# A change to a kernel

A Trainium2 kernel in raw Bass. Each change is traced through the code before it is run; then its result is given, and at the end why.

## The inputs

From the reference program:

~~~python
kernel_name = 'mk_gnn_ffn_d1_gnn_r32_0107b0'
~~~

The reference program's inputs, by name, type and shape:

~~~text
x: float32 [625, 256]
src: int32 [20000]
dst: int32 [20000]
L0_gnn_W0: float32 [512, 256]
L0_gnn_b0: float32 [256]
L0_gnn_W1: float32 [512, 256]
L0_gnn_b1: float32 [256]
L0_gnn_W2: float32 [512, 256]
L0_gnn_b2: float32 [256]
L0_gnn_Wf: float32 [1024, 256]
L0_gnn_bf: float32 [256]
L0_ffn_Wg: float32 [256, 8]
L0_ffn_bg: float32 [8]
L0_ffn_W1: float32 [8, 256, 512]
L0_ffn_b1: float32 [8, 512]
L0_ffn_W2: float32 [8, 512, 256]
L0_ffn_b2: float32 [8, 256]
~~~

## The kernel

This version passes the check below. Parts that the changes do not touch are left out, as marked.

~~~python
import concourse.bass as bass
from concourse import mybir
from contextlib import ExitStack
import numpy as np
NODES = 625
EDGES = 20000
D = 256
LEVELS = 3
EXPERTS = 8
HID = 512
EPS = 1e-5
P = 128
NT = -(-NODES // P)
NPAD = NT * P
LAST = NODES - (NT - 1) * P
KC = D // P
HC = HID // P
EP = 125
ET = EDGES // EP
# ... lines 20 to 31 stand in the diff
SLOT_TILES = MAX_TILES + AHEAD
def build(nc, x, src, dst, W, B, Wf, bf, Wg, bg, W1, b1, W2, b2, out):
    f32, f32r = mybir.dt.float32, mybir.dt.float32r
    bf16, i32, i16, u32 = mybir.dt.bfloat16, mybir.dt.int32, mybir.dt.int16, mybir.dt.uint32
    ALU = mybir.AluOpType
    ACT = mybir.ActivationFunctionType
    AX = mybir.AxisListType
    ds = bass.ds
    ys_dram = nc.dram_tensor("ys_rows", [MAX_TILES * P, D], f32, kind="Internal").ap()
    ctx = ExitStack()
    with ctx:
        def sb(name, shape, dt, scope=ctx):
            return scope.enter_context(nc.sbuf_tensor(name, shape, dt))
        def sem(name):
            return ctx.enter_context(nc.semaphore(name))
# ... lines 47 to 52 left out
        ident = sb("ident", [P, P], f32)
        ones_rowf = sb("ones_rowf", [1, P], f32)
        ones_sq = sb("ones_sq", [P, P], f32r)
# ... lines 56 to 62 left out
        newton = sb("newton", [P, NT], f32)
        iota_lo = sb("iota_lo", [P, P], i16)
        gnn = ExitStack()
# ... lines 66 to 84 stand in the diff
        ys_hi = sb("ys_hi", [P, NT, 2 * D], f32r, gnn)
        ys_lo = sb("ys_lo", [P, NT, 2 * D], f32r, gnn)
# ... lines 87 to 111 stand in the diff
        b2_bc = sb("b2_bc", [P, EXPERTS, D], f32, ffn)
        x2 = sb("x2", [P, NT, D], f32, ffn)
        x2_hi = sb("x2_hi", [P, NT, D], f32r, ffn)
        x2_lo = sb("x2_lo", [P, NT, D], f32r, ffn)
        x2_t = sb("x2_t", [P, KC, NPAD], f32, ffn)
# ... lines 117 to 148 left out
        y_back = sb("y_back", [P, NT, 2, D], f32, ffn)
        ffn.close()
        bank = [ctx.enter_context(nc.psum_tensor(f"bank{i}", [P, 512], f32)) for i in range(2)]
        cnt_ps = ctx.enter_context(nc.psum_tensor("cnt_ps", [P, 1024], f32))
        bank += [cnt_ps[:, 0:512], cnt_ps[:, 512:1024]]
        bank += [ctx.enter_context(nc.psum_tensor("bank4", [P, 512], f32))]
        g_ps = [ctx.enter_context(nc.psum_tensor(f"g_ps{i}", [P, 512], f32)) for i in range(3)]
# ... lines 156 to 161 stand in the diff
        ffn_w_in = sem("ffn_w_in")
        ffn_b_in = sem("ffn_b_in")
        consts = sem("consts")
        x_zeroed = sem("x_zeroed")
        pool_chain = sem("pool_chain")
        w_split = sem("w_split")
        b_split = sem("b_split")
# ... lines 169 to 181 stand in the diff
        xn_t_done = sem("xn_t_done")
# ... lines 183 to 194 stand in the diff
        ys_hi_done = sem("ys_hi_done")
        ys_ready = sem("ys_ready")
        z_done = sem("z_done")
# ... lines 198 to 221 left out
        out_stored = sem("out_stored")
        block = ctx.enter_context(nc.Block())
        x_rows = x[0:(NT - 1) * P, :].rearrange("(t p) d -> p t d", p=P)
# ... lines 225 to 242 stand in the diff
            for i, b in enumerate(B + [bf]):
                sp.dma_start(b_rows[i:i + 1, :], b.unsqueeze(0)).then_inc(small_in, 16)
            for l in range(LEVELS + 1):
                if l:
                    sp.wait_ge(w_split, l)
                if l < LEVELS:
                    sp.dma_start(w_stage[:, 0:2, :, :],
                                 W[l].rearrange("(h k p) d -> p h k d", h=2, k=KC)).then_inc(w_in[l], 16)
                sp.dma_start(w_stage[:, 2, :, :],
                             Wf[l * D:(l + 1) * D, :].rearrange("(k p) d -> p k d", k=KC)).then_inc(w_in[l], 16)
            sp.dma_start(wg_sb[:], Wg.rearrange("(k p) e -> p k e", k=KC)).then_inc(ffn_w_in, 16)
            sp.dma_start(bg_row[:], bg.unsqueeze(0)).then_inc(ffn_w_in, 16)
            for e in range(EXPERTS):
                sp.dma_start(w1_sb[:, e, :, :], W1[e].rearrange("(k p) h -> p k h", k=KC)).then_inc(ffn_w_in, 16)
                sp.dma_start(w2_sb[:, e, :, :], W2[e].rearrange("(k p) d -> p k d", k=HC)).then_inc(ffn_w_in, 16)
# ... lines 258 to 260 left out
            sp.wait_ge(x1_ready, NT)
            for e in range(EXPERTS):
                sp.dma_start(b1_bc[:, e, :], b1[e].partition_broadcast(P)).then_inc(ffn_b_in, 16)
            sp.dma_start(b2_bc[:], b2.rearrange("e d -> (e d)").partition_broadcast(P)
                         .rearrange("p (e d) -> p e d", e=EXPERTS)).then_inc(ffn_b_in, 16)
            sp.wait_ge(route_ready, 1)
            tiles = sp.value_load(owner_i[0:1, SLOT_TILES:SLOT_TILES + 1], min_val=MIN_TILES, max_val=MAX_TILES)
            sp.wait_ge(rows_filled, 16)
            with sp.Fori(0, tiles) as s:
                sp.wait_ge(y_ready, s + 1)
                sp.dma_start(ys_dram[ds(s * P, P), :], y_sb[:, ds(s, 1), :]).then_inc(y_stored, 16)
            for t in range(NT):
                rows = P if t < NT - 1 else LAST
                sp.wait_ge(out_ready, t + 1)
                sp.dma_start(out[t * P:t * P + rows, :], x1_sb[0:rows, t, :]).then_inc(out_stored, 16)
            sp.wait_ge(out_stored, 16 * NT)
        @block.gpsimd
        def _(pool):
            n = [0]
            def chain(ins):
                n[0] += 1
                ins.then_inc(pool_chain, 1)
                pool.wait_ge(pool_chain, n[0])
            pool.memset(x_sb[:, NT - 1, :], 0.0).then_inc(x_zeroed, 1)
            chain(pool.memset(ident[:], 0.0))
            pool.affine_select(out=ident[:], in_=ident[:], compare_op=ALU.not_equal, fill=1.0, base=0,
# ... lines 287 to 308 stand in the diff
            pool.wait_ge(small_in, 16 * (LEVELS + 1))
            chain(pool.tensor_copy(b_hi[:], b_rows[:]))
            pool.tensor_tensor(b_lo[:], b_rows[:], b_hi[:].bitcast(f32), ALU.subtract).then_inc(b_split, 1)
            def split_weights(l):
                r = l % 2
                pool.wait_ge(w_in[l], 32 if l < LEVELS else 16)
                if l >= 2:
# ... lines 316 to 323 stand in the diff
                pool.wait_ge(pool_chain, n[0])
                for i, part in parts:
                    pool.tensor_tensor(w_lo[:, r, :, i * D:(i + 1) * D], part,
                                       w_hi[:, r, :, i * D:(i + 1) * D].bitcast(f32), ALU.subtract)\
                        .then_inc(pool_chain, 1)
# ... lines 329 to 344 stand in the diff
                      allow_small_or_imprecise_dtypes=True).then_inc(ffn_consts, 1)
            pool.iota(node_id[:], pattern=[[P, NT]], base=0, channel_multiplier=1,
                      allow_small_or_imprecise_dtypes=True).then_inc(ffn_consts, 1)
            pool.iota(iota_s[:], pattern=[[1, SLOT_TILES], [0, EXPERTS]], base=0, channel_multiplier=0,
                      allow_small_or_imprecise_dtypes=True).then_inc(ffn_consts, 1)
            pool.memset(zeros_e[:], 0.0).then_inc(ffn_consts, 1)
            pool.iota(iota_slot[:], pattern=[[P, SLOT_TILES], [1, P]], base=0, channel_multiplier=0,
                      allow_small_or_imprecise_dtypes=True).then_inc(ffn_consts, 1)
# ... lines 353 to 355 left out
            pool.sem_inc(rows_stored, 1)
# ... lines 357 to 365 left out
        def _(act):
            act.wait_ge(var_ready, 1)
            act.activation(std[:], var_eps[:], ACT.Sqrt).then_inc(std_ready, 1)
            for i, (h, c) in enumerate(Z_OUT):
                act.wait_ge(ht_f_done, i + 1)
                a, b = HALVES[h]
                act.copy(ht_hi[:, c, a:b], ht_f[:, c, a:b]).then_inc(ht_hi_done, 1)
            def ys_upper(l, t):
# ... lines 374 to 392 stand in the diff
                        ys_upper(l, t)
                for i, (h, c) in enumerate(Z_OUT):
                    act.wait_ge(ht_f_done, 4 * (l + 1) + i + 1)
                    a, b = HALVES[h]
                    act.copy(ht_hi[:, c, a:b], ht_f[:, c, a:b]).then_inc(ht_hi_done, 1)
            act.wait_ge(var_ready, 2)
            act.activation(std[:], var_eps[:], ACT.Sqrt).then_inc(std_ready, 1)
            for i in range(KC * NT):
                pass
            for s in range(2):
                act.wait_ge(gathered, s + 1)
                if s:
                    act.wait_ge(up_done, s)
                act.copy(xt[:], gather_ps()).then_inc(xt_ready, 1)
# ... lines 407 to 410 left out
            tiles = act.value_load(owner_i[0:1, SLOT_TILES:SLOT_TILES + 1], min_val=MIN_TILES, max_val=MAX_TILES)
            with act.Fori(0, tiles) as s:
# ... lines 413 to 416 left out
                act.copy(xt[:], gather_ps()).then_inc(xt_ready, 1)
        @block.vector
        def _(dve):
            n = [0]
            def chain(ins):
                n[0] += 1
                ins.then_inc(vec, 1)
                dve.wait_ge(vec, n[0])
            def layer_norm_stats(tile_of, round_):
# ... lines 426 to 431 left out
                dve.tensor_scalar(var_eps[:], mv[:, :, 1], EPS, None, ALU.add).then_inc(var_ready, 1)
# ... lines 433 to 435 left out
                chain(dve.tensor_tensor(newton[:], newton[:], var_eps[:], ALU.mult))
                chain(dve.tensor_scalar(newton[:], newton[:], -0.5, 1.5, ALU.mult, ALU.add))
                chain(dve.tensor_tensor(rstd[:], rstd[:], newton[:], ALU.mult))
            dve.wait_ge(edges_in, 32)
            dve.tensor_single_scalar(hi_nat[:], src_nat[:], 7, ALU.arith_shift_right).then_inc(vec, 1)
            chain_after = dve.tensor_single_scalar(lo_nat[:], src_nat[:], P - 1, ALU.bitwise_and)
            n[0] += 1
            chain(chain_after)
# ... lines 444 to 486 stand in the diff
                dve.tensor_scalar(xn[:, t, :], x_sb[:, t, :], mv[:, t, 0:1], rstd[:, t:t + 1],
                                  ALU.subtract, ALU.mult).then_inc(xn_ready, 1)
            def ht_lower(i):
                h, c = Z_OUT[i % 4]
                a, b = HALVES[h]
                dve.wait_ge(ht_hi_done, i + 1)
                dve.tensor_tensor(ht_lo[:, c, a:b], ht_f[:, c, a:b], ht_hi[:, c, a:b].bitcast(f32),
                                  ALU.subtract).then_inc(ht_ready, 1)
            def ys_lower(l, t):
                k = l * NT + t
                dve.wait_ge(ys_hi_done, k + 1)
                dve.tensor_tensor(ys_lo[:, t, :], bank[ys_bank(l, t)][:, :], ys_hi[:, t, :].bitcast(f32),
                                  ALU.subtract).then_inc(ys_ready, 1)
            for i, (h, c) in enumerate(Z_OUT):
                dve.wait_ge(xn_t_done, i + 1)
                a, b = HALVES[h]
# ... lines 503 to 537 stand in the diff
                        ys_lower(l, t)
                for i, (h, c) in enumerate(Z_OUT):
                    a, b = HALVES[h]
                    dve.wait_ge(z_done, 4 * l + i + 1)
                    dve.scalar_tensor_tensor(ht_f[:, c, a:b], bank[i][:, 0:b - a], 0.0, rdeg[:, a:b],
                                             ALU.max, ALU.mult).then_inc(ht_f_done, 1)
                    ht_lower(4 * (l + 1) + i)
            dve.wait_ge(g_done, 1)
            for t in range(NT):
                dve.tensor_tensor(x1_sb[:, t, :], g_tile(t), x_sb[:, t, :], ALU.add).then_inc(x1_ready, 1)
            dve.wait_ge(x1_ready, NT)
            layer_norm_stats(lambda t: x1_sb[:, t, :], 2)
            for t in range(NT):
                dve.tensor_scalar(x2[:, t, :], x1_sb[:, t, :], mv[:, t, 0:1], rstd[:, t:t + 1],
                                  ALU.subtract, ALU.mult).then_inc(x2_ready, 1)
# ... lines 553 to 555 left out
            for i in range(NT):
                dve.wait_ge(x2_t_ps, i + 1)
                dve.tensor_copy(x2_t[:, :, i * P:(i + 1) * P],
                                bank[i % 2][:, 0:D].rearrange("p (k s) -> p k s", k=KC)).then_inc(x2_t_ready, 1)
# ... lines 560 to 570 left out
            for k in range(2):
                last = dve.tensor_tensor(pick[:, k, :, :], iota_e[:], best_f[:, :, k:k + 1].broadcast_to((P, NT, EXPERTS)),
# ... lines 573 to 615 left out
            for k in range(2):
                last = dve.tensor_tensor(slot_pick[:, k, :, :], pick[:, k, :, :], slot[:], ALU.mult)
# ... lines 618 to 627 left out
            with dve.Fori(0, tiles) as s:
                dve.wait_ge(t_done, s + 1)
                dve.tensor_copy(h_t[:], bank[2].rearrange("p (k s) -> p k s", k=HC)).then_inc(h_t_ready, 1)
# ... lines 631 to 646 left out
        def _(pe):
            def exact3(out_, lhs, rhs, first, last):
                (lh, ll), (rh, rl) = lhs, rhs
                pe.matmul(out_, lh, rh, start=first, stop=False, skip_group_check=True)
                pe.matmul(out_, lh, rl, start=False, stop=False, skip_group_check=True)
                return pe.matmul(out_, ll, rh, start=False, stop=last, skip_group_check=True)
            pe.wait_ge(consts, 1)
            pe.wait_ge(edge_nat_done, 2)
            for a in range(2):
                for j in range(EH):
# ... lines 657 to 673 stand in the diff
                last.then_inc(xn_t_done, 1)
            def ys_product(l, t):
                r, cols, o = l % 2, slice(t * P, (t + 1) * P), bank[ys_bank(l, t)]
                for k in range(KC):
                    exact3(o[:, :], (ht_hi[:, k, cols], ht_lo[:, k, cols]),
                           (w_hi[:, r, k, 0:2 * D], w_lo[:, r, k, 0:2 * D]), k == 0, False)
                pe.matmul(o[:, D:2 * D], row_pick[:, l, :], b_hi[:], start=False, stop=False,
                          skip_group_check=True)
                pe.matmul(o[:, D:2 * D], row_pick[:, l, :], b_lo[:], start=False, stop=True,
                          skip_group_check=True).then_inc(ys_done, 1)
            def g_product(l, t):
                r, cols = l % 2, slice(t * P, (t + 1) * P)
                for k in range(KC):
                    last = exact3(g_tile(t), (ht_hi[:, k, cols], ht_lo[:, k, cols]),
                                  (w_hi[:, r, k, 2 * D:], w_lo[:, r, k, 2 * D:]), False,
                                  l == LEVELS and k == KC - 1)
                return last
            pe.wait_ge(b_split, 2)
            for t in range(NT):
                pe.matmul(g_tile(t), row_pick[:, LEVELS, :], b_hi[:], start=t % 2 == 0, stop=False,
# ... lines 694 to 738 stand in the diff
                    for t in range(NT):
                        pe.wait_ge(ht_ready, 4 * l + (2 if t < 3 else 4))
# ... lines 741 to 764 stand in the diff
                last = g_product(LEVELS, t)
            last.then_inc(g_done, 1)
# ... lines 767 to 774 left out
            for t in range(NT):
                pe.wait_ge(x2_t_ready, t + 1)
                o = bank[4][:, t * EXPERTS:(t + 1) * EXPERTS]
                for k in range(KC):
                    pe.matmul(o, x2_t[:, k, t * P:(t + 1) * P], wg_sb[:, k, :], start=k == 0, stop=False,
                              skip_group_check=True)
# ... lines 781 to 787 left out
            def gather(s):
                pe.wait_ge(hot_ready, s + 1)
                for k in range(KC):
                    o = bank[0][:, k * P:(k + 1) * P]
                    for t in range(NT):
                        pe.matmul(o, x2_hi[:, t, k * P:(k + 1) * P], hot_slot[:, t, :], start=t == 0, stop=False,
                                  skip_group_check=True)
# ... lines 795 to 841 left out
~~~

## The check

Each version is built for the chip and then run in the instruction-level simulator with its race detector on. The run must end, and the outputs must be finite and agree with the reference within bounds. A version can fail by a data race, a semaphore race, a deadlock, NaN or inf, wrong values, a read of memory that it has not written, or a refusal by the build. The simulator fills memory that was never written with NaN and refuses most reads of bytes that still belong to an earlier tile.

## Change 1, to the kernel above

~~~diff
--- before.py
+++ after.py
@@ -20,12 +20,17 @@
 EH = 2
 EQ = ET // EH
 assert EP * ET == EDGES and EQ * EH == ET and EQ <= P
-WD = 32
-NW = NPAD // WD
-GROUPS = NT
-WPG = NW // GROUPS
-SHIFT = ET
-RING = 8
+CT = 5
+CHUNKS = ET // CT
+UNROLL = 4
+TURNS = CHUNKS // UNROLL
+WD = 48
+AW = NPAD + WD
+MAX_PASSES = -(-NODES // WD)
+KEY = 1024
+EXACT = 4096
+COVER = EXACT // (CT * EP)
+SEGMENTS = 4
 MAX_TILES = (2 * NODES + EXPERTS * (P - 1)) // P
 MIN_TILES = -(-2 * NODES // P)
 AHEAD = 3
@@ -66,19 +71,15 @@
         w_stage = sb("w_stage", [P, 3, KC, D], f32, gnn)
         w_hi = sb("w_hi", [P, 2, KC, 3 * D], f32r, gnn)
         w_lo = sb("w_lo", [P, 2, KC, 3 * D], f32r, gnn)
-        w_diff = sb("w_diff", [P, KC, D], f32, gnn)
         b_rows = sb("b_rows", [LEVELS + 1, D], f32, gnn)
         b_hi = sb("b_hi", [LEVELS + 1, D], f32r, gnn)
         b_lo = sb("b_lo", [LEVELS + 1, D], f32r, gnn)
         row_pick = sb("row_pick", [LEVELS + 1, LEVELS + 1, P], f32r, gnn)
-        a_f = sb("a_f", [P, NT, P], f32, gnn)
-        a_hi = sb("a_hi", [P, NT, NPAD], f32r, gnn)
-        a_lo = sb("a_lo", [P, NT, NPAD], f32r, gnn)
-        deg = sb("deg", [P, P], f32, gnn)
+        a_f = sb("a_f", [P, NT, AW], f32, gnn)
+        a_hi = sb("a_hi", [P, NT, AW], f32r, gnn)
         rdeg = sb("rdeg", [P, NPAD], f32, gnn)
-        dg_f = sb("dg_f", [P, P], f32, gnn)
+        dg_f = sb("dg_f", [P, NT, P], f32, gnn)
         dg_hi = sb("dg_hi", [P, NT, P], f32r, gnn)
-        dg_lo = sb("dg_lo", [P, NT, P], f32r, gnn)
         ht_f = sb("ht_f", [P, KC, NPAD], f32, gnn)
         ht_hi = sb("ht_hi", [P, KC, NPAD], f32r, gnn)
         ht_lo = sb("ht_lo", [P, KC, NPAD], f32r, gnn)
@@ -87,25 +88,28 @@
         xn = x1_sb
         src_nat = sb("src_nat", [EQ, EH, EP], i32, gnn)
         dst_nat = sb("dst_nat", [EQ, EH, EP], i32, gnn)
+        dst_chunk = sb("dst_chunk", [CHUNKS, CT * EP], i32, gnn)
         hi_nat = sb("hi_nat", [EQ, EH, EP], i32, gnn)
         lo_nat = sb("lo_nat", [EQ, EH, EP], i32, gnn)
         edge_nat = sb("edge_nat", [EQ, 2, EH, EP], f32, gnn)
-        edge_col = sb("edge_col", [EP, 2, ET], f32, gnn)
-        span = sb("span", [EQ, 2, EH], f32, gnn)
-        tile_id = sb("tile_id", [EQ, 2, EH], f32, gnn)
-        win_lo = sb("win_lo", [EQ, EH, NW], f32, gnn)
-        touch_a = sb("touch_a", [EQ, EH, NW], f32, gnn)
-        touch = sb("touch", [EQ, EH, NW], f32, gnn)
-        reach = sb("reach", [EQ, 2, EH, NW], f32, gnn)
-        reach_col = sb("reach_col", [2 * EH * NW, 1], f32, gnn)
-        reach_row = sb("reach_row", [1, 2, EH, NW], f32, gnn)
-        range_row = sb("range_row", [1, 4, NW], f32, gnn)
-        zero_row = sb("zero_row", [1, NW], f32, gnn)
-        range_i = sb("range_i", [1, 3, NW], i32, gnn)
-        iota_key = sb("iota_key", [P, NT, NPAD], i16, gnn)
-        hot_lo = sb("hot_lo", [EP, RING, P], bf16, gnn)
-        hot_key = sb("hot_key", [EP, RING, NT, WD], bf16, gnn)
-        zeros_bf = sb("zeros_bf", [1, NT * WD], bf16, gnn)
+        edge_key = sb("edge_key", [EP, ET], f32, gnn)
+        edge_rel = sb("edge_rel", [EP, 2, ET], f32, gnn)
+        edge_turn = sb("edge_turn", [EP, 2, UNROLL * CT], f32, gnn)
+        span = sb("span", [CHUNKS, 2], f32, gnn)
+        span_diag = sb("span_diag", [CHUNKS, 2, CHUNKS], f32, gnn)
+        span_bc = sb("span_bc", [P, 2, CHUNKS], f32, gnn)
+        width = sb("width", [1, CHUNKS], f32, gnn)
+        widest = sb("widest", [1, 1], f32, gnn)
+        steps = sb("steps", [1, MAX_PASSES], f32, gnn)
+        needed = sb("needed", [1, MAX_PASSES], f32, gnn)
+        covers = sb("covers", [CHUNKS, CHUNKS], f32, gnn)
+        cover_row = sb("cover_row", [1, 2], f32, gnn)
+        meta = sb("meta", [1, 2], f32, gnn)
+        meta_i = sb("meta_i", [1, 2], i32, gnn)
+        base_i = sb("base_i", [1, CHUNKS], i32, gnn)
+        iota_key = sb("iota_key", [P, NT, WD], i16, gnn)
+        hot_lo = sb("hot_lo", [EP, UNROLL * CT, P], bf16, gnn)
+        hot_key = sb("hot_key", [EP, UNROLL * CT, NT, WD], bf16, gnn)
         gnn.close()
         ffn = ExitStack()
         b1_bc = sb("b1_bc", [P, EXPERTS, HID], f32, ffn)
@@ -156,6 +160,7 @@
         def g_tile(t):
             return g_ps[t // 2][:, (t % 2) * D:(t % 2) * D + D]
         edges_in = sem("edges_in")
+        chunks_in = sem("chunks_in")
         x_in = sem("x_in")
         small_in = sem("small_in")
         w_in = [sem(f"w_in{l}") for l in range(LEVELS + 1)]
@@ -169,13 +174,16 @@
         ffn_consts = sem("ffn_consts")
         vec = sem("vec")
         edge_nat_done = sem("edge_nat_done")
-        reach_done = sem("reach_done")
+        span_ready = sem("span_ready")
+        span_ps = sem("span_ps")
+        covers_ready = sem("covers_ready")
+        covers_ps = sem("covers_ps")
         edge_t_done = sem("edge_t_done")
         edge_col_done = sem("edge_col_done")
-        reach_t_done = sem("reach_t_done")
-        reach_col_done = sem("reach_col_done")
-        reach_row_ps = sem("reach_row_ps")
-        ranges_ready = sem("ranges_ready")
+        base_ready = sem("base_ready")
+        a_zeroed = sem("a_zeroed")
+        window_moved = sem("window_moved")
+        pass_begun = sem("pass_begun")
         var_ready = sem("var_ready")
         std_ready = sem("std_ready")
         xn_ready = sem("xn_ready")
@@ -183,12 +191,12 @@
         ht_hi_done = sem("ht_hi_done")
         ht_f_done = sem("ht_f_done")
         ht_ready = sem("ht_ready")
-        pair_ready = sem("pair_ready")
-        pair_free = sem("pair_free")
-        window_done = sem("window_done")
-        window_free = sem("window_free")
-        a_hi_done = sem("a_hi_done")
-        a_lo_done = sem("a_lo_done")
+        turn_ready = sem("turn_ready")
+        hot_chunk = sem("hot_chunk")
+        chunk_free = sem("chunk_free")
+        chunk_done = sem("chunk_done")
+        a_written = sem("a_written")
+        a_complete = sem("a_complete")
         cnt_done = sem("cnt_done")
         dg_done = sem("dg_done")
         ys_done = sem("ys_done")
@@ -225,18 +233,19 @@
         HALVES = [(0, 3 * P), (3 * P, NPAD)]
         Z_OUT = [(h, c) for h in range(2) for c in range(KC)]
         def ys_bank(l, t):
-            return 4 if l == 0 or t % 2 == 0 else 0
+            return (4, 2, 3)[t % 3] if l == 0 else (4, 0)[t % 2]
+        SEG_TILES = [[0, 1], [2, 3], [4], []]
         def gather_ps():
             return bank[0][:, 0:D].rearrange("p (k s) -> p k s", k=KC)
-        def load_range(eng, w):
-            first = eng.value_load(range_i[0:1, 0, ds(w, 1)], min_val=0, max_val=ET - 1)
-            end = eng.value_load(range_i[0:1, 1, ds(w, 1)], min_val=1, max_val=ET)
-            shift = eng.value_load(range_i[0:1, 2, ds(w, 1)], min_val=1, max_val=SHIFT + NW * ET)
-            return first, end, shift
+        def passes(eng):
+            return eng.value_load(meta_i[0:1, 0:1], min_val=1, max_val=MAX_PASSES)
+        def window_start(eng, c):
+            return eng.value_load(base_i[0:1, ds(c, 1)], min_val=0, max_val=NPAD)
         @block.sync
         def _(sp):
             sp.dma_start(dst_nat[:], dst.rearrange("(j q e) -> q j e", j=EH, e=EP)).then_inc(edges_in, 16)
             sp.dma_start(src_nat[:], src.rearrange("(j q e) -> q j e", j=EH, e=EP)).then_inc(edges_in, 16)
+            sp.dma_start(dst_chunk[:], dst.rearrange("(c e) -> c e", c=CHUNKS)).then_inc(chunks_in, 16)
             sp.wait_ge(x_zeroed, 1)
             sp.dma_start(x_sb[:, 0:NT - 1, :], x_rows).then_inc(x_in, 16)
             sp.dma_start(x_sb[0:LAST, NT - 1, :], x[(NT - 1) * P:NODES, :]).then_inc(x_in, 16)
@@ -287,22 +296,18 @@
                                pattern=[[-1, P]], channel_multiplier=1).then_inc(consts, 1)
             pool.iota(iota_lo[:], pattern=[[1, P]], base=0, channel_multiplier=0,
                       allow_small_or_imprecise_dtypes=True).then_inc(consts, 1)
-            pool.iota(win_lo[:], pattern=[[0, EH], [WD, NW]], base=0, channel_multiplier=0,
+            pool.iota(iota_key[:], pattern=[[KEY, NT], [1, WD]], base=0, channel_multiplier=0,
                       allow_small_or_imprecise_dtypes=True).then_inc(consts, 1)
-            pool.iota(tile_id[:, 0, :], pattern=[[EQ, EH]], base=1, channel_multiplier=1,
+            pool.iota(steps[:], pattern=[[WD, MAX_PASSES]], base=0, channel_multiplier=0,
                       allow_small_or_imprecise_dtypes=True).then_inc(consts, 1)
-            pool.iota(tile_id[:, 1, :], pattern=[[-EQ, EH]], base=ET, channel_multiplier=-1,
-                      allow_small_or_imprecise_dtypes=True).then_inc(consts, 1)
-            pool.iota(iota_key[:], pattern=[[NPAD, NT], [1, NPAD]], base=0, channel_multiplier=0,
-                      allow_small_or_imprecise_dtypes=True).then_inc(consts, 1)
-            pool.memset(zeros_bf[:], 0.0).then_inc(consts, 1)
-            pool.memset(zero_row[:], 0.0).then_inc(consts, 1)
             pool.memset(ones_rowf[:], 1.0).then_inc(consts, 1)
             pool.memset(ones_sq[:].bitcast(f32), 1.0).then_inc(consts, 1)
             pool.memset(ones_bf[:], 1.0).then_inc(consts, 1)
             chain(pool.memset(tri_bf[:], 0.0))
             pool.affine_select(out=tri_bf[:], in_=tri_bf[:], compare_op=ALU.is_ge, fill=1.0, base=0,
                                pattern=[[-1, P]], channel_multiplier=1).then_inc(consts, 1)
+            pool.memset(a_f[:], 0.0).then_inc(a_zeroed, 1)
+            pool.memset(a_hi[:].bitcast(f32), 0.0).then_inc(a_zeroed, 1)
             pool.wait_ge(consts, 1)
             pool.tensor_copy(row_pick[:], ident[0:LEVELS + 1, 0:LEVELS + 1].unsqueeze(2)
                              .broadcast_to((LEVELS + 1, LEVELS + 1, P))).then_inc(b_split, 1)
@@ -316,8 +321,8 @@
                     pool.wait_ge(z_done if l - 2 < LEVELS else g_done, 4 * (l - 1))
                 parts = [(2, w_stage[:, 2, :, :])]
                 if l < LEVELS:
-                    chain(pool.tensor_tensor(w_diff[:], w_stage[:, 0, :, :], w_stage[:, 1, :, :], ALU.subtract))
-                    parts = [(0, w_stage[:, 1, :, :]), (1, w_diff[:]), (2, w_stage[:, 2, :, :])]
+                    chain(pool.tensor_tensor(w_stage[:, 0, :, :], w_stage[:, 0, :, :], w_stage[:, 1, :, :], ALU.subtract))
+                    parts = [(0, w_stage[:, 1, :, :]), (1, w_stage[:, 0, :, :]), (2, w_stage[:, 2, :, :])]
                 for i, part in parts:
                     pool.tensor_copy(w_hi[:, r, :, i * D:(i + 1) * D], part).then_inc(pool_chain, 1)
                     n[0] += 1
@@ -329,16 +334,7 @@
                     n[0] += 1
                 pool.wait_ge(pool_chain, n[0])
                 pool.sem_inc(w_split, 1)
-            def split_group(g):
-                pool.wait_ge(a_hi_done, WPG * (g + 1))
-                pool.tensor_tensor(a_lo[:, :, g * P:(g + 1) * P], a_f[:],
-                                   a_hi[:, :, g * P:(g + 1) * P].bitcast(f32), ALU.subtract).then_inc(a_lo_done, 1)
-            split_weights(0)
-            for g in range(GROUPS):
-                split_group(g)
-                if g == 0:
-                    split_weights(1)
-            for l in range(2, LEVELS + 1):
+            for l in range(LEVELS + 1):
                 split_weights(l)
             pool.wait_ge(x1_ready, NT)
             pool.iota(iota_e[:], pattern=[[0, NT], [1, EXPERTS]], base=0, channel_multiplier=0,
@@ -374,19 +370,30 @@
                 n = l * NT + t
                 act.wait_ge(ys_done, n + 1)
                 act.copy(ys_hi[:, t, :], bank[ys_bank(l, t)][:, :]).then_inc(ys_hi_done, 1)
-            act.sem_inc(window_free, 2)
-            for g in range(GROUPS):
-                if g >= 1:
-                    act.wait_ge(a_lo_done, g)
-                with act.Fori(0, WPG // 2) as i:
-                    for half in range(2):
-                        act.wait_ge(window_done, i * 2 + (g * WPG + half + 1))
-                        pane = bank[half][:, 0:NT * WD].rearrange("p (n w) -> p n w", n=NT)
-                        act.copy(a_f[:, :, ds(i * (2 * WD) + half * WD, WD)], pane)
-                        act.copy(a_hi[:, :, ds(i * (2 * WD) + (g * P + half * WD), WD)], pane)\
-                            .then_inc(a_hi_done, 1)
-                        act.drain().then_inc(window_free, 1)
-                ys_upper(0, g)
+            def write_turn(turn, g):
+                for c in range(UNROLL):
+                    pane = bank[c % 2][:, 0:NT * WD].rearrange("p (n w) -> p n w", n=NT)
+                    start = window_start(act, g * UNROLL + c)
+                    act.wait_ge(chunk_done, turn * UNROLL + (c + 1))
+                    act.copy(a_f[:, :, ds(start, WD)], pane).then_inc(a_written, 1)
+                    act.copy(a_hi[:, :, ds(start, WD)], pane)
+            act.wait_ge(a_zeroed, 2)
+            act.wait_ge(base_ready, 1)
+            act.sem_inc(a_written, 1)
+            for i in range(SEGMENTS):
+                with act.Fori(i * TURNS // SEGMENTS, (i + 1) * TURNS // SEGMENTS) as g:
+                    write_turn(g, g)
+                if i:
+                    for t in SEG_TILES[i - 1]:
+                        ys_upper(0, t)
+            n_passes = passes(act)
+            with act.If(n_passes > 1):
+                with act.Fori(1, n_passes) as v:
+                    act.wait_ge(base_ready, v + 1)
+                    act.sem_inc(pass_begun, 1)
+                    with act.Fori(0, TURNS) as g:
+                        write_turn(v * TURNS + g, g)
+            act.drain().then_inc(a_complete, 1)
             for l in range(LEVELS):
                 if l:
                     for t in range(NT):
@@ -444,43 +451,37 @@
             dve.tensor_copy(edge_nat[:, 0, :, :], lo_nat[:]).then_inc(edge_nat_done, 1)
             dve.scalar_tensor_tensor(edge_nat[:, 1, :, :], hi_nat[:], float(NPAD), dst_nat[:], ALU.mult, ALU.add)\
                 .then_inc(edge_nat_done, 1)
-            dve.wait_ge(consts, 6)
-            for j in range(EH):
-                dve.tensor_reduce(span[:, 0, j:j + 1], dst_nat[:, j, :], AX.X, ALU.min)
-                last = dve.tensor_reduce(span[:, 1, j:j + 1], dst_nat[:, j, :], AX.X, ALU.max)
-            chain(last)
-            for j in range(EH):
-                last = dve.tensor_scalar(touch_a[:, j, :], win_lo[:, j, :], span[:, 1, j:j + 1], None, ALU.is_le)
-            chain(last)
-            for j in range(EH):
-                dve.tensor_scalar(touch[:, j, :], win_lo[:, j, :], float(WD), span[:, 0, j:j + 1],
-                                  ALU.add, ALU.is_gt).then_inc(vec, 1)
-                n[0] += 1
-            dve.wait_ge(vec, n[0])
-            chain(dve.tensor_tensor(touch[:], touch[:], touch_a[:], ALU.mult))
-            for k in range(2):
-                for j in range(EH):
-                    dve.tensor_scalar(reach[:, k, j, :], touch[:, j, :], tile_id[:, k, j:j + 1], None, ALU.mult)\
-                        .then_inc(reach_done, 1)
+            dve.wait_ge(chunks_in, 16)
+            dve.tensor_reduce(span[:, 0:1], dst_chunk[:], AX.X, ALU.min)
+            chain(dve.tensor_reduce(span[:, 1:2], dst_chunk[:], AX.X, ALU.max))
+            dve.wait_ge(consts, 1)
+            for i in range(2):
+                dve.tensor_scalar(span_diag[:, i, :], ident[0:CHUNKS, 0:CHUNKS], span[:, i:i + 1], None, ALU.mult)\
+                    .then_inc(span_ready, 1)
             dve.wait_ge(edge_t_done, 1)
-            dve.tensor_copy(edge_col[:], bank[0][0:EP, 0:2 * ET].rearrange("p (a t) -> p a t", a=2)).then_inc(edge_col_done, 1)
-            dve.wait_ge(reach_t_done, 1)
-            dve.tensor_reduce(reach_col[:], bank[1][0:2 * EH * NW, 0:EQ], AX.X, ALU.max).then_inc(reach_col_done, 1)
-            dve.wait_ge(reach_row_ps, 1)
-            chain(dve.tensor_copy(reach_row[:], bank[4][0:1, 0:2 * EH * NW]
-                                  .rearrange("p (k j w) -> p k j w", k=2, j=EH)))
-            first, end, shift, count = (range_row[:, i, :] for i in range(4))
-            chain(dve.tensor_tensor(end, reach_row[:, 0, 0, :], reach_row[:, 0, 1, :], ALU.max))
-            chain(dve.tensor_tensor(first, reach_row[:, 1, 0, :], reach_row[:, 1, 1, :], ALU.max))
-            chain(dve.tensor_scalar(first, first, -1.0, float(ET), ALU.mult, ALU.add))
-            chain(dve.tensor_scalar(first, first, float(ET - 1), None, ALU.min))
-            chain(dve.scalar_tensor_tensor(end, first, 1.0, end, ALU.add, ALU.max))
-            chain(dve.tensor_tensor(count, end, first, ALU.subtract))
-            dve.wait_ge(consts, 8)
-            chain(dve.tensor_tensor_scan(shift, count, zero_row[:], 0.0, ALU.add, ALU.add))
-            chain(dve.tensor_tensor(shift, shift, end, ALU.subtract))
-            chain(dve.tensor_scalar(shift, shift, float(SHIFT), None, ALU.add))
-            dve.tensor_copy(range_i[:], range_row[:, 0:3, :]).then_inc(ranges_ready, 1)
+            cols = bank[0][0:EP, 0:2 * ET].rearrange("p (a t) -> p a t", a=2)
+            dve.tensor_copy(edge_rel[:, 0, :], cols[:, 0, :]).then_inc(edge_col_done, 1)
+            dve.tensor_copy(edge_key[:], cols[:, 1, :]).then_inc(edge_col_done, 1)
+            dve.wait_ge(span_ps, 1)
+            chain(dve.tensor_copy(span_bc[:], bank[1][:, 0:2 * CHUNKS].rearrange("p (a c) -> p a c", a=2)))
+            def set_windows():
+                dve.tensor_tensor(edge_rel[:, 1, :].rearrange("p (c i) -> p c i", i=CT),
+                                  edge_key[:].rearrange("p (c i) -> p c i", i=CT),
+                                  span_bc[0:EP, 0, :].unsqueeze(2).broadcast_to((EP, CHUNKS, CT)), ALU.subtract)
+                dve.tensor_copy(base_i[:], span_bc[0:1, 0, :]).then_inc(base_ready, 1)
+            chain(dve.tensor_tensor(width[:], span_bc[0:1, 1, :], span_bc[0:1, 0, :], ALU.subtract))
+            chain(dve.tensor_reduce(widest[:], width[:], AX.X, ALU.max))
+            dve.wait_ge(consts, 4)
+            chain(dve.tensor_scalar(needed[:], steps[:], widest[:], None, ALU.is_le))
+            chain(dve.tensor_reduce(meta[:, 0:1], needed[:], AX.X, ALU.add))
+            chain(dve.tensor_scalar(covers[:], span_bc[0:CHUNKS, 0, :], span[:, 1:2], None, ALU.is_le))
+            dve.scalar_tensor_tensor(covers[:], span_bc[0:CHUNKS, 0, :], span[:, 0:1], covers[:],
+                                     ALU.is_ge, ALU.mult).then_inc(covers_ready, 1)
+            dve.wait_ge(covers_ps, 1)
+            chain(dve.tensor_reduce(cover_row[:, 0:1], bank[1][0:1, 128:128 + CHUNKS], AX.X, ALU.max))
+            chain(dve.tensor_scalar(meta[:, 1:2], cover_row[:, 0:1], float(COVER), None, ALU.is_gt))
+            chain(dve.tensor_copy(meta_i[:], meta[:]))
+            set_windows()
             dve.wait_ge(x_in, 32)
             layer_norm_stats(lambda t: x_sb[:, t, :], 1)
             for t in range(NT):
@@ -503,35 +504,46 @@
                 dve.tensor_copy(ht_f[:, c, a:b], bank[i][:, 0:b - a]).then_inc(ht_f_done, 1)
             for i in range(4):
                 ht_lower(i)
-            def degree(g):
-                cols = slice(g * P, (g + 1) * P)
-                dve.wait_ge(cnt_done, g + 1)
-                dve.tensor_scalar(deg[:], cnt_ps[:, cols], 1.0, None, ALU.max).then_inc(vec, 1)
-                dve.tensor_tensor(dg_f[:], cnt_ps[:, cols], ident[:], ALU.mult).then_inc(vec, 1)
-                n[0] += 2
-                dve.wait_ge(vec, n[0])
-                dve.reciprocal(rdeg[:, cols], deg[:]).then_inc(vec, 1)
-                n[0] += 1
-                chain(dve.tensor_copy(dg_hi[:, g, :], dg_f[:]))
-                chain(dve.tensor_tensor(dg_lo[:, g, :], dg_f[:], dg_hi[:, g, :].bitcast(f32), ALU.subtract))
-                dve.sem_inc(dg_done, 1)
-            dve.wait_ge(ranges_ready, 1)
-            dve.wait_ge(edge_col_done, 1)
-            for g in range(GROUPS):
-                with dve.Fori(g * WPG, (g + 1) * WPG) as w:
-                    first_t, end_t, shift_t = load_range(dve, w)
-                    with dve.Fori(first_t, end_t) as t:
-                        pair = dve.snap(shift_t + t)
-                        place = dve.snap(pair & (RING - 1))
-                        dve.wait_ge(pair_free, pair)
-                        dve.tensor_scalar(hot_lo[:, ds(place, 1), :], iota_lo[0:EP, :], edge_col[:, 0, ds(t, 1)],
-                                          None, ALU.is_equal)
-                        dve.tensor_scalar(hot_key[:, ds(place, 1), :, :], iota_key[0:EP, :, ds(w * WD, WD)],
-                                          edge_col[:, 1, ds(t, 1)], None, ALU.is_equal).then_inc(pair_ready, 1)
-                ys_lower(0, g)
-                if g:
-                    degree(g - 1)
-            degree(GROUPS - 1)
+            def hot_turn(turn, g):
+                dve.tensor_copy(edge_turn[:], edge_rel[:, :, ds(g * (UNROLL * CT), UNROLL * CT)])\
+                    .then_inc(turn_ready, 1)
+                dve.wait_ge(turn_ready, turn + 1)
+                for c in range(UNROLL):
+                    dve.wait_ge(chunk_free, turn * UNROLL + (c + 1))
+                    for i in range(c * CT, (c + 1) * CT):
+                        dve.tensor_scalar(hot_lo[:, i, :], iota_lo[0:EP, :], edge_turn[:, 0, i:i + 1], None,
+                                          ALU.is_equal)
+                        last = dve.tensor_scalar(hot_key[:, i, :, :], iota_key[0:EP], edge_turn[:, 1, i:i + 1],
+                                                 None, ALU.is_equal)
+                    last.then_inc(hot_chunk, 1)
+            dve.wait_ge(base_ready, 1)
+            dve.wait_ge(edge_col_done, 2)
+            for i in range(SEGMENTS):
+                with dve.Fori(i * TURNS // SEGMENTS, (i + 1) * TURNS // SEGMENTS) as g:
+                    hot_turn(g, g)
+                if i:
+                    for t in SEG_TILES[i - 1]:
+                        ys_lower(0, t)
+            n_passes = passes(dve)
+            with dve.If(n_passes > 1):
+                with dve.Fori(1, n_passes) as v:
+                    dve.wait_ge(a_written, v * CHUNKS + 1)
+                    dve.tensor_scalar(span_bc[:, 0, :], span_bc[:, 0, :], float(WD), float(NPAD),
+                                      ALU.add, ALU.min).then_inc(window_moved, 1)
+                    dve.wait_ge(window_moved, v)
+                    set_windows()
+                    dve.wait_ge(base_ready, v + 1)
+                    dve.sem_inc(pass_begun, 1)
+                    with dve.Fori(0, TURNS) as g:
+                        hot_turn(v * TURNS + g, g)
+            dve.wait_ge(cnt_done, 1)
+            cnt = cnt_ps[:, 0:NPAD]
+            dve.tensor_tensor(dg_f[:], cnt.rearrange("p (t m) -> p t m", t=NT),
+                              ident[:].unsqueeze(1).broadcast_to((P, NT, P)), ALU.mult).then_inc(dg_done, 1)
+            dve.tensor_scalar(rdeg[:], cnt, 1.0, None, ALU.max).then_inc(dg_done, 1)
+            dve.wait_ge(dg_done, 2)
+            dve.tensor_copy(dg_hi[:], dg_f[:]).then_inc(dg_done, 1)
+            chain(dve.reciprocal(rdeg[:], rdeg[:]))
             for l in range(LEVELS):
                 if l:
                     for t in range(NT):
@@ -657,17 +669,20 @@
                     o = a * ET + j * EQ
                     last = pe.transpose(bank[0][0:EP, o:o + EQ], edge_nat[:, a, j, :], ident[0:EQ, 0:EQ])
             last.then_inc(edge_t_done, 1)
-            pe.wait_ge(reach_done, 2 * EH)
-            pe.transpose(bank[1][0:2 * EH * NW, 0:EQ], reach[:].rearrange("q k j w -> q (k j w)"),
-                         ident[0:EQ, 0:EQ]).then_inc(reach_t_done, 1)
-            pe.wait_ge(reach_col_done, 1)
-            pe.transpose(bank[4][0:1, 0:2 * EH * NW], reach_col[:], ident[0:2 * EH * NW, 0:2 * EH * NW])\
-                .then_inc(reach_row_ps, 1)
+            pe.wait_ge(consts, 6)
+            pe.wait_ge(span_ready, 2)
+            pe.matmul(bank[1][:, 0:2 * CHUNKS], ones_sq[0:CHUNKS, :].bitcast(f32),
+                      span_diag[:].rearrange("q a c -> q (a c)"), start=True, stop=True).then_inc(span_ps, 1)
+            pe.wait_ge(covers_ready, 1)
+            pe.matmul(bank[1][:, 128:128 + CHUNKS], ones_sq[0:CHUNKS, :].bitcast(f32), covers[:],
+                      start=True, stop=True).then_inc(covers_ps, 1)
             pe.wait_ge(edge_t_done, 1)
             for i, (h, c) in enumerate(Z_OUT):
                 a, b = HALVES[h]
                 if i == 0:
-                    pe.wait_ge(edge_col_done, 1)
+                    pe.wait_ge(edge_col_done, 2)
+                if i == 1:
+                    pe.wait_ge(base_ready, 1)
                 for t in range(a // P, b // P):
                     pe.wait_ge(xn_ready, t + 1)
                     last = pe.transpose(bank[i][:, t * P - a:(t + 1) * P - a], xn[:, t, c * P:(c + 1) * P], ident[:])
@@ -694,45 +709,54 @@
                           skip_group_check=True)
                 pe.matmul(g_tile(t), row_pick[:, LEVELS, :], b_lo[:], start=False, stop=False,
                           skip_group_check=True)
-            pe.wait_ge(consts, 12)
-            pe.wait_ge(ranges_ready, 1)
+            def sum_turn(turn, g):
+                for c in range(UNROLL):
+                    pane = bank[c % 2][:, 0:NT * WD]
+                    start = window_start(pe, g * UNROLL + c)
+                    pe.wait_ge(hot_chunk, turn * UNROLL + (c + 1))
+                    for i in range(c * CT, (c + 1) * CT):
+                        last = pe.matmul(pane, hot_lo[:, i, :], hot_key[:, i, :, :].rearrange("p n w -> p (n w)"),
+                                         start=i == c * CT, stop=False, skip_group_check=True)
+                    last.then_inc(chunk_free, 1)
+                    pe.wait_ge(a_written, turn * UNROLL + (c + 1))
+                    pe.matmul(pane, ident[:], a_f[:, :, ds(start, WD)], start=False, stop=True,
+                              skip_group_check=True).then_inc(chunk_done, 1)
+            pe.wait_ge(consts, 8)
+            pe.wait_ge(base_ready, 1)
+            pe.wait_ge(a_zeroed, 2)
             pe.wait_ge(ht_f_done, 4)
-            pe.sem_inc(pair_free, SHIFT + RING - 1)
-            pe.sem_inc(pair_ready, SHIFT - 1)
-            for g in range(GROUPS):
-                with pe.Fori(g * (WPG // 2), (g + 1) * (WPG // 2)) as w2:
-                    for half in range(2):
-                        w = w2 * 2 + half
-                        pane = bank[half][:, 0:NT * WD]
-                        first_t, end_t, shift_t = load_range(pe, w)
-                        pe.wait_ge(window_free, w + 1)
-                        pe.matmul(pane, zeros_bf[:, 0:P], zeros_bf[:], start=True, stop=False, skip_group_check=True)
-                        with pe.Fori(first_t, end_t) as t:
-                            pair = pe.snap(shift_t + t)
-                            place = pe.snap(pair & (RING - 1))
-                            pe.wait_ge(pair_ready, pair)
-                            pe.matmul(pane, hot_lo[:, ds(place, 1), :].rearrange("p a m -> p (a m)"),
-                                      hot_key[:, ds(place, 1), :, :].rearrange("p a n w -> p (a n w)"),
-                                      start=False, stop=False, skip_group_check=True).then_inc(pair_free, 1)
-                        pe.matmul(pane, zeros_bf[:, 0:P], zeros_bf[:], start=False, stop=True,
-                                  skip_group_check=True).then_inc(window_done, 1)
-                if g == 0:
+            pe.sem_inc(chunk_free, UNROLL)
+            for i in range(SEGMENTS):
+                with pe.Fori(i * TURNS // SEGMENTS, (i + 1) * TURNS // SEGMENTS) as g:
+                    sum_turn(g, g)
+                if i == 0:
                     pe.wait_ge(w_split, 1)
                     pe.wait_ge(ht_ready, 4)
-                if g:
-                    pe.wait_ge(ys_ready, g)
-                ys_product(0, g)
-                g_product(0, g)
-                cols = slice(g * P, (g + 1) * P)
-                pe.wait_ge(a_lo_done, g + 1)
-                if g:
-                    pe.wait_ge(dg_done, g)
-                for u in range(NT):
-                    pe.matmul(cnt_ps[:, cols], ones_sq[:], a_hi[:, u, cols], start=u == 0, stop=False,
-                              skip_group_check=True)
-                    last = pe.matmul(cnt_ps[:, cols], ones_sq[:], a_lo[:, u, cols], start=False,
-                                     stop=u == NT - 1, skip_group_check=True)
+                for t in SEG_TILES[i]:
+                    if t >= 3:
+                        pe.wait_ge(ys_ready, t - 2)
+                    ys_product(0, t)
+            n_passes = passes(pe)
+            with pe.If(n_passes > 1):
+                with pe.Fori(1, n_passes) as v:
+                    pe.wait_ge(base_ready, v + 1)
+                    pe.sem_inc(pass_begun, 1)
+                    with pe.Fori(0, TURNS) as g:
+                        sum_turn(v * TURNS + g, g)
+            large = pe.value_load(meta_i[0:1, 1:2], min_val=0, max_val=1)
+            pe.wait_ge(a_complete, 1)
+            pe.wait_ge(ys_ready, NT)
+            parts = [slice(0, 512), slice(512, NPAD)]
+            def degrees(ones, a_t):
+                for cols in parts:
+                    for u in range(NT):
+                        last = pe.matmul(cnt_ps[:, cols], ones, a_t[:, u, cols], start=u == 0, stop=u == NT - 1,
+                                         skip_group_check=True)
                 last.then_inc(cnt_done, 1)
+            with pe.If(large > 0):
+                degrees(ones_sq[:].bitcast(f32), a_f)
+            with pe.Else():
+                degrees(ones_sq[:], a_hi)
             for l in range(LEVELS):
                 if l:
                     pe.wait_ge(w_split, l + 1)
@@ -741,24 +765,32 @@
                         if t >= 2:
                             pe.wait_ge(ys_ready, l * NT + t - 1)
                         ys_product(l, t)
-                    for t in range(NT):
-                        g_product(l, t)
-                if l == 0:
-                    pe.wait_ge(dg_done, GROUPS)
-                for i, (h, c) in enumerate(Z_OUT):
-                    a, b = HALVES[h]
-                    o = bank[i]
-                    m = slice(c * P, (c + 1) * P)
-                    ms = slice(D + c * P, D + (c + 1) * P)
-                    for u in range(NT):
-                        if i == 0:
-                            pe.wait_ge(ys_ready, l * NT + (u + 1 if l == 0 else max(u + 1, NT - 1)))
-                        exact3(o[:, 0:b - a], (ys_hi[:, u, m], ys_lo[:, u, m]),
-                               (a_hi[:, u, a:b], a_lo[:, u, a:b]), u == 0, False)
-                    for j in range(a // P, b // P):
-                        last = exact3(o[:, j * P - a:(j + 1) * P - a], (ys_hi[:, j, ms], ys_lo[:, j, ms]),
-                                      (dg_hi[:, j, :], dg_lo[:, j, :]), False, j == b // P - 1)
-                    last.then_inc(z_done, 1)
+                for t in range(NT):
+                    g_product(l, t)
+                def z_sums(y_parts, a_t, dg_t):
+                    for i, (h, c) in enumerate(Z_OUT):
+                        a, b = HALVES[h]
+                        o = bank[i]
+                        m = slice(c * P, (c + 1) * P)
+                        ms = slice(D + c * P, D + (c + 1) * P)
+                        for u in range(NT):
+                            if i == 0:
+                                pe.wait_ge(ys_ready, l * NT + (u + 1 if l == 0 else max(u + 1, NT - 1)))
+                            for y in y_parts:
+                                pe.matmul(o[:, 0:b - a], y[:, u, m], a_t[:, u, a:b], start=u == 0 and y is y_parts[0],
+                                          stop=False, skip_group_check=True)
+                        if l == 0 and i == 0:
+                            pe.wait_ge(dg_done, 3)
+                        for j in range(a // P, b // P):
+                            for y in y_parts:
+                                last = pe.matmul(o[:, j * P - a:(j + 1) * P - a], y[:, j, ms], dg_t[:, j, :],
+                                                 start=False, stop=j == b // P - 1 and y is y_parts[-1],
+                                                 skip_group_check=True)
+                        last.then_inc(z_done, 1)
+                with pe.If(large > 0):
+                    z_sums([ys_hi[:].bitcast(f32), ys_lo[:].bitcast(f32)], a_f, dg_f)
+                with pe.Else():
+                    z_sums([ys_hi, ys_lo], a_hi, dg_hi)
             pe.wait_ge(w_split, LEVELS + 1)
             for t in range(NT):
                 pe.wait_ge(ht_ready, 4 * LEVELS + (2 if t < 3 else 4))
~~~

### Trace

1. The diff, in order.
 - Constants: WD=48, CT=5, CHUNKS=160/5=32, UNROLL=4, TURNS=8, AW=688, MAX_PASSES=14, KEY=1024.
 - SBUF: `w_diff`, `a_lo`, `dg_lo`, `deg` and the reach/range tensors go; `a_f` and `a_hi` become [P, NT, 688]; `edge_key`, `edge_rel`, `edge_turn`, `span*`, `covers`, `meta*` and `base_i` arrive; `iota_key` shrinks.
 - Semaphores: the pair/window/range set is replaced by turn, chunk, base, pass and a_written ones.
 - `ys_bank` uses banks 4, 2, 3 at level 0; loads come from `meta_i` and `base_i`.
 - Sync: `dst_chunk` load.
 - Pool: new `iota_key` and `steps`, zeroing of `a_f`/`a_hi`, weight difference in place.
 - ScalarE: `write_turn`. VectorE: spans, `set_windows`, `hot_turn`, degrees. TensorE: span broadcast, `sum_turn`, `degrees`, `z_sums` with If/Else.

2. Do the consts counts hold? Increments in order: ident 1, iota_lo 2, iota_key 3, steps 4, ones_rowf 5, ones_sq 6, ones_bf 7, tri_bf 8. VectorE waits 4 before `steps`, TensorE waits 6 before `ones_sq` and 8 before the sums. `iota_lo` and `iota_key` come under 4 as well. Each is covered.

3. Does space grow? Per partition `a_lo` frees 12800 bytes, `w_diff` 2048, `dg_lo` 2560, and `iota_key` drops from 6400 to 480 bytes. `hot_key` grows from 2560 to 20*240*2=9600, `hot_lo` from 2048 to 5120, `a_hi` by 960, and `a_f` from 2560 to 13760. Removals come near the additions, so no sum is needed. A pane is 5*48=240 fp32, inside one bank.

4. Does the chunk loop stall? `act.sem_inc(a_written, 1)` lets chunk 0 pass `pe.wait_ge(a_written, 0*4+1)`. `pe.sem_inc(chunk_free, UNROLL)` gives 4, so VectorE passes waits 1 to 4 in turn 0. Turn 1, c=0 waits for 5, met by chunk 0's last hot matmul. Chunk 31 waits a_written>=32, which is 1 plus 31 copies. ScalarE chunk 31 waits chunk_done>=32. No cycle.
 Segments are turns [0,2), [2,4), [4,6), [6,8). TensorE issues tiles 0 and 1 after segment 0, ScalarE evacuates them after segment 1, and VectorE likewise. Tile 3 reuses bank 4 after ys_ready>=1, tile 4 reuses bank 2 after ys_ready>=2. These close.

5. Is the pane's bank free when TensorE reuses it? ScalarE writes `act.copy(a_f[...], pane).then_inc(a_written, 1)` and then `act.copy(a_hi[...], pane)` with no increment. Take chunk 2, bank 0. TensorE passed a_written>=2 in chunk 1, which proves only that chunk 0's `a_f` copy is done. Chunk 2's first matmul then waits only for hot_chunk>=3, from VectorE, whose own waits come from TensorE. Chunk 0's `a_hi` copy still reads bank 0 and nothing printed orders it before that matmul. The removed `act.drain().then_inc(window_free, 1)` did order it. In time the `a_hi` copy is short (about 340 ns by the Trainium skill's ScalarE PSUM figure for 240 elements), while TensorE must first run chunk 1's fp32 identity product and VectorE must finish ten more ops per chunk. This is a possible race, dependent on schedule or on how strictly order is judged. It stays open.

6. Does the edge key agree with the new iota? The iota: `pool.iota(iota_key[:], pattern=[[KEY, NT], [1, WD]]...` gives n*1024 + w, n 0..4, w 0..47; the largest is 4143, fitting i16. The key side: the line `dve.scalar_tensor_tensor(edge_nat[:, 1, :, :], hi_nat[:], float(NPAD), dst_nat[:], ALU.mult, ALU.add)` is a context line in the hunk, so it still multiplies by 640. The transposed key goes to `edge_key` by `cols[:, 1, :]`, and `set_windows` subtracts only the chunk's minimum dst: edge_rel[1] = hi*640 + dst - base.
 Numbers, with dst-base=5 in one pass:
 - hi=0 gives 5, which equals iota 0*1024+5: match.
 - hi=1 gives 645; iota holds 0..47, 1024..1071, 2048..2095, 3072..3119, 4096..4143: none.
 - hi=2 gives 1285, hi=3 gives 1925, hi=4 gives 2565: none.

7. Could anything rescale the key later? `edge_turn` copies `edge_rel` unchanged, and `hot_turn` compares it to `iota_key` with `ALU.is_equal`. Later passes only add 48 to the base. A wide chunk with hi=1 and rel=384 gives 1024, which lights row block 1 at w=0, a column 384 away from the right one. So no pass repairs it; aliases put edges in false places.

8. Consequence: every edge whose source is node 128 or above (hi 1 to 4, about four fifths of a 625-node graph) is dropped from `a_f` and `a_hi`, or misplaced. Counts `cnt_ps` fall, `rdeg` uses max(count, 1), and the neighbour sums lose most terms. Values are finite, since both matrices are zeroed by `a_zeroed` and the floor of 1 keeps the reciprocal finite. The GNN result and the routing after it differ widely from the reference.

9. Other places. `base_i` rewrite in a later pass waits a_written>=v*32+1, so ScalarE and TensorE have loaded every start of the previous pass. `a_f` column bounds: base is at most 640, and 640+48=688=AW. The span matmul uses columns 0..63 of bank 1 and covers 128..159, and transpose i=1 waits base_ready, after both reads. `z_sums` raises z_done four times per level in either branch. The f32 branch (`large`) and the other hold the same adjacency, in `a_f` and `a_hi`, so both inherit step 8.

10. Weighing. The multiplier 640 against an iota stride of 1024 spoils the adjacency on every schedule. The unordered `a_hi` read against bank reuse in step 5 is a second, timing-dependent exposure that may be reported as a race. No deadlock or build limit was found. The forecast is finite wrong outputs.

Verdict before the run: it gives wrong values (chance of passing: 3 in 100).

### Result

The version failed with a data race.

~~~text
RaceCondition: Single-core race (core 0)
WRITE(edge_turn) without proper synchronization with prior op READ(edge_turn) which is DVE instruction #53, but this WRITE is only synchronized with DVE instructions through #52.
Prior Instruction I-1046 : DVE TensorScalarPtr wait:S[chunk_free]>=R[DVE_tmp_1043] out=[dt.bfloat16@hot_lo_set:[[2560, 125], [1, 128]]] in=[dt.int16@iota_lo_set:[[128, 125], [1, 128]], dt.float32@edge_turn_set:[[40, 125], [1, 1]]] op0=AluOpType.is_equal reverse0=False op1=AluOpType.bypass reverse1=False apply_transpose=False is_tensor_scalar_addr=False is_scalar_tensor_tensor=False is_tensor_tensor_scan=False negate_second_output=False 
Current Instruction I-1031 : DVE TensorCopy out=[dt.float32@edge_turn_set:[[40, 125], [1, 40]]] in=[dt.float32@edge_rel_set:R[DVE_tmp_1036][[320, 125], [160, 2], [1, 20]]]  update:S[turn_ready]++1
~~~

## Trying a fix

The message names two VectorE instructions: the `tensor_copy` that refills `edge_turn`, and #53, a `hot_lo` comparison that read it after a `chunk_free` wait. The refill is ordered only through #52. In `hot_turn`, `turn_ready` proves the copy and what VectorE issued before it, not the comparisons after it. Turn 0's `chunk_free` waits of 1 to 4 are met by `pe.sem_inc(chunk_free, UNROLL)`, so turn 1 may overwrite unread values. A repair must wait for every comparison of the previous turns: each chunk's last one raises `hot_chunk`, hence a wait for `turn * UNROLL`, with no new semaphore. The same slip stands in `write_turn` (step 5): `a_written` leaves the `a_hi` copy uncovered, so that copy must precede the counted one. Step 6's arithmetic also holds: keys step by `NPAD`, `iota_key` by `KEY`.

~~~diff
--- before.py
+++ after.py
@@ -376,6 +376,6 @@
                     start = window_start(act, g * UNROLL + c)
                     act.wait_ge(chunk_done, turn * UNROLL + (c + 1))
+                    act.copy(a_hi[:, :, ds(start, WD)], pane)
                     act.copy(a_f[:, :, ds(start, WD)], pane).then_inc(a_written, 1)
-                    act.copy(a_hi[:, :, ds(start, WD)], pane)
             act.wait_ge(a_zeroed, 2)
             act.wait_ge(base_ready, 1)
@@ -450,5 +450,5 @@
             chain(chain_after)
             dve.tensor_copy(edge_nat[:, 0, :, :], lo_nat[:]).then_inc(edge_nat_done, 1)
-            dve.scalar_tensor_tensor(edge_nat[:, 1, :, :], hi_nat[:], float(NPAD), dst_nat[:], ALU.mult, ALU.add)\
+            dve.scalar_tensor_tensor(edge_nat[:, 1, :, :], hi_nat[:], float(KEY), dst_nat[:], ALU.mult, ALU.add)\
                 .then_inc(edge_nat_done, 1)
             dve.wait_ge(chunks_in, 16)
@@ -506,4 +506,5 @@
                 ht_lower(i)
             def hot_turn(turn, g):
+                dve.wait_ge(hot_chunk, turn * UNROLL)
                 dve.tensor_copy(edge_turn[:], edge_rel[:, :, ds(g * (UNROLL * CT), UNROLL * CT)])\
                     .then_inc(turn_ready, 1)
~~~

Before turn k exactly 4k `hot_chunk` increments have been issued by VectorE itself, so the new wait ends and orders every read of `edge_turn`. The swapped copies put both bank reads under `a_written`, with counts unchanged. Keys reach 4*1024+624=4720, exact in fp32, and rows cannot alias. No space is added. The remaining risk is a further fault in the later passes or the degree and sum branches, which this early stop hid. Passing is more likely than not. Chance of passing: 77 in 100.

The patched version passed the check.

The run confirms that the three edits together pass; none was run alone, and the patched version was not run on a chip. The `hot_chunk` wait cures the reported fault. The swap also makes TensorE's next identity product wait for the `a_hi` copy as well as the `a_f` copy. The change's design stays whole.

## Why change 1 failed

The rule comes from the message: matmuls of TensorE among themselves apart, a write must be ordered behind every earlier compute access of the same bytes by a wait, direct or through another engine, that covers that access or a later compute instruction of the engine that made it, on one engine too, where an explicit drain also serves. Before the change the scalars had no buffer that the loop refilled: the comparisons took them from `edge_col`, written once before the loop.

Step 5's pane follows the same rule across engines: a bank may be overwritten only after a wait that covers its last reader. The removed `act.drain().then_inc(window_free, 1)` covered it.

For a chip the case is unclear. The Trainium skill's PSUM page calls VectorE's queue strict FIFO; its VectorE page measures stale reads after a write, not this write after a read. The named pair has 39 ops between; likely harmless there, not run.

The trace in hindsight. No step visited the reuse of `edge_turn`. Step 4 ran the same loop, found that "VectorE passes waits 1 to 4 in turn 0" and stopped at the absence of deadlock; step 7 looked only at the value copied. Whether one engine's program order is enough to protect a buffer was never asked.

Step 10 ranked wrong values first, but outputs are compared only after the run ends, and this race comes at turn 1 on any input. Steps 6 to 8 do hold: `float(NPAD)` against a stride of `KEY` is a real error, and the patched version has `float(KEY)`. Step 5's open read of the pane by the `a_hi` copy is sound too; the patched version orders it by placing that copy before the one that raises `a_written`. Neither was reached in the failing run's report. Step 3 left out `dg_f`, which grows from 512 to 2560 bytes, and the new `dst_chunk`, which takes 2500.

To carry over. When a loop refills a single buffer, look for a wait on the last reader of the previous trip before the refill, even when both run on one engine. As proof of that last reader, discount any wait that an initial `sem_inc` before the loop already satisfies.
